# A change to a kernel

A Trainium2 kernel in Tile. Each change is traced through the code before it is run; then its result is given, and at the end why.

## The inputs

From the reference program:

~~~python
kernel_name = 'mk_macaron_d1_jaxref_r8_a7ddfe'
_drawn_inputs = setup_inputs
def setup_inputs(seed: int=0):
    np.random.seed(seed)
    _w = jnp.asarray
    def _L0_attn_setup():
        import jax, jax.numpy as jnp
        import numpy as np
        H = 32
        DN = 128
        DR = 64
        DV = 128
        DQ = DN + DR
        HID = 512
        NEG_INF = -1e+30
        key = jax.random.key(seed)
        k0, k1, k2, k3 = jax.random.split(key, 4)
        B, S = (4, 128)
        hidden_states = jax.random.normal(k0, (B, S, HID), dtype=jnp.float32)
        wq = jax.random.normal(k1, (HID, H * DQ), dtype=jnp.float32) * 0.02
        wkv = jax.random.normal(k2, (HID, H * (DN + DV) + DR), dtype=jnp.float32) * 0.02
        wo = jax.random.normal(k3, (H * DV, HID), dtype=jnp.float32) * 0.02
        return {'hidden_states': hidden_states, 'wq': wq, 'wkv': wkv, 'wo': wo}
    _L0_attn_in = _L0_attn_setup()
    def _L0_ffn_setup():
        import jax, jax.numpy as jnp
        import numpy as np
        BATCH, SEQ, D = (2, 256, 512)
        K, TOPK, RANK = (64, 16, 16)
        ALPHA = 32.0
        SCALING = ALPHA / RANK
        key = jax.random.key(seed)
        k1, k2, k3, k4 = jax.random.split(key, 4)
        x = jax.random.normal(k1, (BATCH, SEQ, D), dtype=jnp.float32)
        A = jax.random.normal(k2, (K, RANK, D), dtype=jnp.float32) * 0.02
        B = jax.random.normal(k3, (K, D, RANK), dtype=jnp.float32) * 0.02
        Wr = jax.random.normal(k4, (K, D), dtype=jnp.float32) * 0.02
        return {'x': x, 'A': A, 'B': B, 'Wr': Wr}
    _L0_ffn_in = _L0_ffn_setup()
    _d = {'L0_attn_hidden_states': _L0_attn_in['hidden_states'], 'L0_attn_wq': _L0_attn_in['wq'], 'L0_attn_wkv': _L0_attn_in['wkv'], 'L0_attn_wo': _L0_attn_in['wo'], 'L0_ffn_A': _L0_ffn_in['A'], 'L0_ffn_B': _L0_ffn_in['B'], 'L0_ffn_Wr': _L0_ffn_in['Wr']}
    _x0 = _d['L0_attn_hidden_states']
    _d['L0_attn_hidden_states'] = jax.random.normal(jax.random.fold_in(jax.random.key(seed), 1), (4, 256, 512), dtype=_x0.dtype)
    del _x0
    return _d
def setup_inputs(seed=0):
    import zlib
    import numpy as np
    out = dict(_drawn_inputs(seed))
    spreads = {}
    factors = {'L0_attn_wq': 4.189, 'L0_ffn_A': 2.73, 'L0_ffn_Wr': 2.896}
    for name, (base, spread) in spreads.items():
        noise = np.random.default_rng([zlib.crc32(name.encode()), seed]).standard_normal(out[name].shape)
        drawn = base * np.exp(spread * noise) if base else spread * noise
        out[name] = jnp.asarray(drawn.astype(out[name].dtype))
    for name, factor in factors.items():
        out[name] = (out[name] * factor).astype(out[name].dtype)
    return out
~~~

## The kernel

This version passes the check below. Parts that the changes do not touch are left out, as marked.

~~~python
from contextlib import ExitStack
import concourse.bass as bass
import concourse.tile as tile
from concourse import mybir
from concourse._compat import with_exitstack
from concourse.masks import make_identity
F32 = mybir.dt.float32
AF = mybir.ActivationFunctionType
ALU = mybir.AluOpType
AX = mybir.AxisListType
P = 128
B, S, D = 4, 256, 512
N = B * S
NT = N // P
DC = D // P
H, DN, DR, DV = 32, 128, 64, 128
DQ = DN + DR
HG = 2
NG = H // HG
E, R = 64, 16
KR = E * R
KC = KR // P
SCALE = DQ ** -0.5
EPS = 1e-5
MASKED = -1e30
TAKEN = -3e38
# ... lines 27 to 38 left out
):
    nc = tc.nc
    const = ctx.enter_context(tc.tile_pool(name="const", bufs=1))
    small = ctx.enter_context(tc.tile_pool(name="small", bufs=4))
    scratch = ctx.enter_context(
        tc.tile_pool(name="scratch", bufs=1, space=bass.MemoryType.DRAM)
    )
    turning = ctx.enter_context(
        tc.tile_pool(name="turning", bufs=3, space=bass.MemoryType.DRAM)
    )
    xscope = ctx.enter_context(ExitStack())
    xpool = xscope.enter_context(tc.tile_pool(name="xop", bufs=1))
    vpool = xscope.enter_context(tc.tile_pool(name="wv", bufs=1))
    ps_mm = ctx.enter_context(tc.tile_pool(name="ps_mm", bufs=5, space=bass.MemoryType.PSUM))
    ps_s = ctx.enter_context(tc.tile_pool(name="ps_s", bufs=1, space=bass.MemoryType.PSUM))
    ps_t = ctx.enter_context(tc.tile_pool(name="ps_t", bufs=2, space=bass.MemoryType.PSUM))
    x = const.tile([P, NT, D], F32, tag="x", name="x")
    def load_x(ts):
        for t in ts:
            nc.sync.dma_start(x[:, t, :], x_in[t * P : (t + 1) * P, :])
    load_x((0, 1))
    wr_sb = const.tile([P, DC, E], F32, tag="wr", name="wr_sb")
    nc.sync.dma_start(wr_sb, wr_t.rearrange("(c p) e -> p c e", p=P))
    ident = const.tile([P, P], F32, tag="ident", name="ident")
    make_identity(nc, ident)
    eps = const.tile([P, 1], F32, tag="eps", name="eps")
    nc.gpsimd.memset(eps, EPS)
    warm = const.tile([P, 1], F32, tag="warm", name="warm")
    nc.scalar.activation(warm, eps, AF.Sqrt)
    zeros = const.tile([P, P], F32, tag="zeros", name="zeros")
    nc.vector.memset(zeros, 0.0)
    idle = ps_s.tile([P, 512], F32, tag="s", name="idle")
    for _ in range(14):
        nc.tensor.matmul(idle[:, 0:P], lhsT=zeros, rhs=zeros, start=True, stop=True)
    def norm_stats(ts, name):
        n = len(ts)
        mv = small.tile([P, n, 2], F32, tag="mv", name=f"mv_{name}")
        for j, t in enumerate(ts):
            st = small.tile([P, nc.vector.BN_STATS_DIM], F32, tag="st", name=f"st_{name}_{t}")
            tc.keep_in_program_order(nc.vector.bn_stats(out=st, in_=x[:, t, :]))
            nc.vector.bn_aggr(out=mv[:, j, :], in_=st)
        std = small.tile([P, n], F32, tag="std", name=f"std_{name}")
        nc.scalar.activation(std, mv[:, :, 1], AF.Sqrt, bias=eps)
        minus = small.tile([P, n], F32, tag="minus", name=f"minus_{name}")
        nc.scalar.mul(minus, mv[:, :, 0], -1.0)
        rstd = small.tile([P, n], F32, tag="rstd", name=f"rstd_{name}")
        nc.vector.reciprocal(rstd, std)
        bias = small.tile([P, n], F32, tag="bias", name=f"bias_{name}")
# ... lines 87 to 89 left out
    def normed(pool, ts, name, made=None):
        made = made or [pool.tile([P, D], F32, tag="xn", name=f"xn_{name}_{t}") for t in ts]
        for t, xn, (rstd, bias) in zip(ts, made, norm_stats(ts, f"{name}_{ts[0]}")):
            nc.scalar.activation(xn, x[:, t, :], AF.Identity, bias=bias, scale=rstd)
        return made
    def turned_x(xn, name):
        pt = ps_t.tile([P, DC, P], F32, tag="pt", name=f"ptx_{name}")
        for c in range(DC):
            nc.tensor.transpose(pt[:, c, :], xn[:, c * P : (c + 1) * P], ident)
        return pt
    STEPS = (
# ... lines 101 to 108 left out
    STEPS_LATE = (
# ... lines 110 to 117 left out
    READS = (
        (0, 0, 0), (1, 1, 0), (0, 1, 0), (0, 1, 1), (1, 1, 1), (0, 0, 1), (1, 0, 0), (1, 1, 2)
    )
    LAST = (3, 4, 5, 6)
    def left_sums(eng, s, a11, a12, a21, a22, *of, pinned=False, between=None):
        s3 = s[3] if len(s) > 3 else a21
        r11, r12, r21, r22 = of or (a11, a12, a21, a22)
        for to, a, b, op in (
            (s[0], r21, r22, ALU.add),
            (s[1], s[0], r11, ALU.subtract),
            (s[2], r12, s[1], ALU.subtract),
            (s3, r11, r21, ALU.subtract),
        ):
# ... lines 131 to 135 left out
        return {"M1": a11, "M2": a12, "M3": s[2], "M4": a22, "M5": s[0], "M6": s[1], "M7": s3}
    def right_sums(eng, t, b11, b12, b21, b22, late=None, pinned=False):
        right, pieces = right_pieces(t, b11, b12, b21, b22)
        late = late or eng
        for piece, on in zip(pieces, (eng, eng, late, late)):
            made = piece(on)
            if pinned:
                tc.keep_in_program_order(made)
                pinned = False
        return right
    def right_pieces(t, b11, b12, b21, b22):
        sums = ((b12, b12, b11), (t[0], b22, b12), (t[1], t[0], b11), (t[2], b21, t[0]))
        pieces = [lambda eng, of=of: eng.tensor_tensor(*of, ALU.subtract) for of in sums]
        return (
            {"M1": b11, "M2": b21, "M3": b22, "M4": t[2], "M5": b12, "M6": t[0], "M7": t[1]},
            pieces,
        )
    def seven(product, read, name, steps=STEPS):
        banks = {}
        for m, b, first, reads in steps:
            if first:
                banks[b] = ps_mm.tile([P, 512], F32, tag="mm", name=f"{name}_{b}")
            product(m, banks[b], first)
            for r in reads:
                read(r, banks[b])
            yield
    def take(steps, n):
        for _ in range(n):
            next(steps, None)
    A_AT = {"M5": 0, "M6": 1, "M7": 2, "M4": 3}
    A_GIVEN = {"M1": (0, 0), "M2": (1, 0), "M3": (1, 1)}
    kept_a = scratch.tile([P, 4, 2, 512], F32, tag="kept_a", name="kept_a")
    kept_b = scratch.tile([P, 4, 4, 256], F32, tag="kept_b", name="kept_b")
    a_v = a_t.rearrange("(c p) k -> p c k", p=P)
    b_v = b_t.rearrange("(c p) d -> p c d", p=P)
    def a_block(k, n):
        return slice(2 * k, 2 * k + 2), slice(512 * n, 512 * n + 512)
    def b_block(k, n):
        return slice(4 * k, 4 * k + 4), slice(256 * n, 256 * n + 256)
    def load_experts(scope, name, side, eng, between):
        pool = scope.enter_context(
            tc.tile_pool(name=f"{name}_w", bufs=1, side=side, reuse_waits="tile")
        )
        b_sb = pool.tile([P, KC, D], F32, tag="b", name=f"b_{name}")
        bt = pool.tile([P, 3, 4, 256], F32, tag="bt", name=f"bt_{name}")
        a_sb = pool.tile([P, DC, KR], F32, tag="a", name=f"a_{name}")
        at = pool.tile([P, 3, 2, 512], F32, tag="at", name=f"at_{name}")
# ... lines 183 to 194 left out
        def keep():
            nc.sync.dma_start(kept_a[:, 0], a_of[1])
            nc.sync.dma_start(kept_a[:, 1:4].rearrange("p t c k -> p (t c k)"), at.rearrange("p t c k -> p (t c k)"))
            nc.sync.dma_start(kept_b[:, 0], b_of[1])
            nc.sync.dma_start(kept_b[:, 1:4].rearrange("p t c d -> p (t c d)"), bt.rearrange("p t c d -> p (t c d)"))
# ... lines 200 to 204 left out
    def load_kept(pool, of, m):
        kept, view, block, shape = (
            (kept_a, a_v, a_block, [P, 2, 512]) if of == "a" else (kept_b, b_v, b_block, [P, 4, 256])
        )
        to = pool.tile(shape, F32, tag=f"{of}_{m}", name=f"{of}_f2_{m}", bufs=1)
        if m in A_GIVEN:
            c, e = block(*A_GIVEN[m])
            nc.sync.dma_start(to, view[:, c, e])
        else:
            nc.sync.dma_start(to, kept[:, A_AT[m]])
        return to
    def ffn(name, pairs, a_sums, b_sums, after, late, aside=None):
        with ExitStack() as scope:
            work = scope.enter_context(
                tc.tile_pool(name=f"{name}_work", bufs=2, side="right", reuse_waits="tile")
            )
            def gates(n, ps):
                sc = work.tile([P, E], F32, tag="sc", name=f"sc_{n}")
                nc.vector.tensor_copy(sc, ps[:, 0:E])
                top = work.tile([P, 8], F32, tag="top", name=f"top_{n}")
                nc.vector.max(out=top, in_=sc)
                left = work.tile([P, E], F32, tag="left", name=f"left_{n}")
# ... lines 227 to 229 left out
                top2 = work.tile([P, 8], F32, tag="top2", name=f"top2_{n}")
                nc.vector.max(out=top2, in_=left)
                left2 = work.tile([P, E], F32, tag="left2", name=f"left2_{n}")
# ... lines 233 to 235 left out
                nmax = work.tile([P, 1], F32, tag="nmax", name=f"nmax_{n}")
# ... lines 237 to 239 left out
                gate = work.tile([P, E], F32, tag="gate", name=f"gate_{n}", bufs=4)
                den = work.tile([P, 1], F32, tag="den", name=f"den_{n}")
# ... lines 242 to 244 left out
                rden = work.tile([P, 1], F32, tag="rden", name=f"rden_{n}")
# ... lines 246 to 248 left out
            def prepare(pair):
# ... lines 250 to 252 left out
                xt = work.tile([P, 2, DC, P], F32, tag="fxT", name=f"fxT_{n}")
# ... lines 254 to 256 left out
                xs = work.tile([P, 4, 2, P], F32, tag="fxs", name=f"fxs_{n}")
# ... lines 258 to 269 left out
                for i, t in enumerate(pair):
                    ps = ps_mm.tile([P, 512], F32, tag="mm", name=f"pr_{name}_{t}")
# ... lines 272 to 281 left out
            def hidden(pair, left, hgs):
                n = f"{name}_{pair[0]}"
                hg = hgs[pair] = work.tile([P, 2, KR], F32, tag="hg", name=f"hg_{n}")
                def product(m, ps, first):
                    for c in range(2):
                        nc.tensor.matmul(
                            ps,
                            lhsT=left[m][:, c, :],
                            rhs=a_right[m][:, c, :],
                            start=first and c == 0,
                            stop=c == 1,
                            skip_group_check=True,
                        )
                def read(r, ps):
                    i, j, adds = READS[r]
                    to = hg[:, i, j * 512 : (j + 1) * 512]
                    if adds == 1:
                        nc.vector.tensor_tensor(to, to, ps, ALU.add)
                    elif adds:
                        nc.vector.tensor_copy(to, ps)
                    else:
                        nc.scalar.copy(to, ps)
# ... lines 304 to 307 left out
            def gated(hg, gate, pinned):
                ek = E // 2
                for j in range(2):
                    for i in range(2):
                        to = hg[:, i, j * 512 : (j + 1) * 512].rearrange("p (e r) -> p e r", r=R)
                        of = gate[i][:, j * ek : (j + 1) * ek].unsqueeze(2)
                        made = nc.gpsimd.tensor_tensor(
                            to, to, of.to_broadcast([P, ek, R]), ALU.mult
                        )
                        if pinned:
                            tc.keep_in_program_order(made)
            def turned(pair, hg):
                n = f"{name}_{pair[0]}"
                hgT = work.tile([P, 2, KC, P], F32, tag="hgT", name=f"hgT_{n}")
                hs = work.tile([P, 3, 4, P], F32, tag="hs", name=f"hs_{n}", bufs=1)
                s1, s2, s4 = (hs[:, i] for i in range(3))
                a11, a12, a21, a22 = (hgT[:, i, j : j + 4] for i in range(2) for j in (0, 4))
                for i, j in ((0, 0), (1, 0), (1, 1), (0, 1)):
                    pool, tag = (ps_t, "pt") if i or j else (ps_s, "s")
                    pt = pool.tile([P, 4, P], F32, tag=tag, name=f"pth_{n}_{i}_{j}")
# ... lines 328 to 344 left out
                def product(m, ps, first):
                    for c in range(4):
                        nc.tensor.matmul(
                            ps[:, 0:256],
                            lhsT=left[m][:, c, :],
                            rhs=b_right[m][:, c, :],
                            start=first and c == 0,
                            stop=c == 3,
                            skip_group_check=True,
                        )
                def read(r, ps):
                    i, j, _ = READS[r]
                    to = x[:, pair[i], j * 256 : (j + 1) * 256]
                    nc.vector.tensor_tensor(to, to, ps[:, 0:256], ALU.add)
# ... lines 359 to 415 left out
    OUTER = {"M1": 0, "M2": 1, "M7": 2, "M4": 3, "M5": 4, "M3": 5, "M6": 6}
    INNER = {"M1": 0, "M2": 1, "M7": 2, "M4": 3, "M5": 4, "M6": 5, "M3": 6}
    xop = [xpool.tile([P, 7, S], F32, tag=f"x{o}", name=f"xop_{o}") for o in range(7)]
    early = [xop[o][:, 6] for o in (6, 5)]
    def inner_sums(o, eng, between=None):
        blocks = [xop[o][:, i] for i in range(4)]
        if o < 2:
            blocks[2] = early[o]
        left_sums(
            eng,
            [xop[o][:, i] for i in (4, 5, 6, 2)],
            *blocks,
            pinned=o > 1,
            between=between,
        )
    def last_outer():
        for of, i in ((early[1], 2), (xop[1][:, 3], 3)):
            tc.keep_in_program_order(
                nc.gpsimd.tensor_tensor(xop[5][:, i], of, xop[6][:, i], ALU.subtract)
            )
# ... lines 436 to 466 left out
    def right_sums_of(p):
        tiles = {}
        def load():
            w = tiles["w"] = opool.tile([P, HG, 512], F32, tag="w", name=f"wo_{p}", bufs=1)
            nc.sync.dma_start(w, wo_v[:, p * HG : (p + 1) * HG, :])
        def one(i):
            w = tiles["w"]
            if i == 0:
                tiles["t"] = opool.tile([P, 3, 256], F32, tag="t", name=f"to_{p}", bufs=1)
            t = [tiles["t"][:, k] for k in range(3)]
            b11, b12, b21, b22 = (
                w[:, k, n * 256 : (n + 1) * 256] for k in range(2) for n in range(2)
            )
            to, a, b = ((b12, b12, b11), (t[0], b22, b12), (t[1], t[0], b11), (t[2], b21, t[0]))[i]
            nc.gpsimd.tensor_tensor(to, a, b, ALU.subtract)
        def keep():
            to = kept_right[p // 4][:, p % 4]
            nc.sync.dma_start(to[:, 0], tiles["w"][:, 0, 256:512])
            nc.sync.dma_start(to[:, 1:4], tiles["t"])
        return load, [lambda i=i: one(i) for i in range(4)], keep
    def two_levels(pool, bufs, name, blocks):
# ... lines 488 to 490 left out
        def made(m):
            t[m] = pool.tile([P, 7, P], F32, tag="w", name=f"{name}_{m}", bufs=bufs)
            right[m] = {n: t[m][:, i] for n, i in inner.items()}
            if m == "M1":
                right["M7"] = right["M1"]
            return t[m]
        def load(m):
            made(m)
            for i, view in enumerate(blocks(*at[m])):
                nc.sync.dma_start(t[m][:, i : i + 3 : 2], view)
        def less(to, a, b):
            return nc.gpsimd.tensor_tensor(to, a, b, ALU.subtract)
        def plain(m):
            return t[m][:, 0:4]
# ... lines 505 to 516 left out
    FIRST_SUMS = ("T", "M1", "M2", "M6o", "M6", "M5", "M3", "M4o")
    weights = {}
    def begin_qk(p):
        weights["qk", p] = two_levels(
            qkpool,
            7,
            f"wqk_{p}",
            lambda k, n: [view[:, 2 * k : 2 * k + 2, p * HG + n, 0:DN] for view in (wq_v, wk_v)],
        )
    def begin_v(k):
        weights["v", k] = two_levels(
            vpool,
            6,
            f"wv_{k}",
            lambda c, n: [wv_v[:, 2 * c : 2 * c + 2, (2 * k + n) * HG + j] for j in range(HG)],
        )
    def load_all(key):
        for m in ("M1", "M5", "M2", "M3"):
            weights[key][1](m)
    def sum_all(key, pinned=False):
        sums = weights[key][2]
        for name in FIRST_SUMS:
            for one in sums[name]:
                made = one()
                if pinned:
                    tc.keep_in_program_order(made)
                    pinned = False
    with ExitStack() as scope:
        experts = load_experts(
            scope, "f1", "right", nc.vector, lambda i: load_x(range(4, NT) if i else (2, 3))
        )
        begin_v(0)
        load_all(("v", 0))
        first_layer = ffn(
# ... lines 551 to 554 left out
            late=True,
            aside=lambda: sum_all(("v", 0), True),
        )
        take(first_layer, 3)
        experts[2]()
    def right_pool(scope, name):
        return scope.enter_context(
            tc.tile_pool(name=name, bufs=2, side="right", reuse_waits="tile")
        )
# ... lines 564 to 569 left out
    mask = pairs.tile([P, 3, P], F32, tag="mask", name="mask", bufs=1)
    nc.gpsimd.memset(mask, 0.0)
    for blk in (0, 2):
        nc.gpsimd.affine_select(
# ... lines 574 to 576 left out
            fill=MASKED,
            base=0,
            pattern=[[-1, P]],
            channel_multiplier=1,
# ... lines 581 to 583 left out
    BLOCK = ((0, 3), (1, 2))
    def chain(*parts):
        for part in parts:
            yield from part
    def make_qk(p):
        if p >= NG:
            return
        right = weights["qk", p][0]
        dst = qks[p] = pairs.tile([P, 4, 2, 512], F32, tag="qk", name=f"qk_{p}")
        def part(blocks, r):
            i, j, _ = READS[r]
            return dst[:, blocks, j, i * S : (i + 1) * S]
        def stage(ms, read, name):
            def product(n, ps, first):
                for i, m in enumerate(ms):
                    nc.tensor.matmul(
                        ps[:, i * S : (i + 1) * S],
                        lhsT=right[m][n],
                        rhs=xop[OUTER[m]][:, INNER[n]],
                        start=first and i == 0,
                        stop=True,
                        skip_group_check=True,
                    )
            def read_all(r, ps):
                read(r, ps[:, 0 : len(ms) * S].rearrange("p (m s) -> p m s", s=S))
            yield from seven(product, read_all, f"pqk_{p}_{name}")
        one, base = slice(1, 2), slice(3, 4)
        def add(to, of, ps):
            nc.vector.tensor_tensor(to, of, ps, ALU.add)
        def m1(r, ps):
            to = part(base, r)
            if READS[r][2]:
                add(to, to, ps)
            else:
                nc.scalar.copy(to, ps)
        def onto_copy(blocks):
            def read(r, ps):
                to = part(blocks, r)
                add(to, to if READS[r][2] else part(base, r).to_broadcast(to.shape), ps)
            return read
        def onto(blocks):
            def read(r, ps):
                to = part(blocks, r)
                add(to, to, ps if ps.shape == to.shape else ps.to_broadcast(to.shape))
            return read
        def m47(r, ps):
            two = part(slice(2, 3), r)
            if READS[r][2]:
                both = part(slice(1, 3), r)
                add(both, both, ps)
            else:
                nc.scalar.copy(part(one, r), ps[:, 0:1])
                add(two, part(base, r), ps[:, 1:2])
            if r in LAST:
                nc.gpsimd.tensor_tensor(part(one, r), part(one, r), two, ALU.add)
        yield from stage(("M1",), m1, "a")
        if p > 0:
# ... lines 641 to 643 left out
        else:
            yield from stage(("M2",), onto_copy(slice(0, 1)), "n")
            yield from stage(("M6",), onto(base), "o")
        yield from stage(("M4", "M7"), m47, "c")
        yield from stage(("M5",), onto(slice(2, 4)), "d")
        if p < 2:
            begin_qk(p + 1)
            load_all(("qk", p + 1))
            sum_all(("qk", p + 1), p == 0)
        yield from stage(("M3",), onto(base), "e")
    vbuf = pairs.tile([P, 6, HG, 512], F32, tag="v", name="vbuf", bufs=1)
    def v_of(p, j, t):
        k, n = divmod(p, 2)
        half, t = divmod(t, 4)
        slot = 2 + 2 * (k % 2) + half if n else half
        return vbuf[:, slot, j, t * P : (t + 1) * P]
    def v_stages(k):
# ... lines 661 to 663 left out
        u = 2 + 2 * (k % 2)
        def stage(ms, read, name, behind=None):
            def product(n, ps, first):
                for i, m in enumerate(ms):
                    for t in range(2):
                        nc.tensor.matmul(
                            ps[:, i * S + t * P : i * S + (t + 1) * P],
                            lhsT=xop[OUTER[m]][:, INNER[n], t * P : (t + 1) * P],
                            rhs=right[m][n],
                            start=first and i == 0 and t == 0,
                            stop=True,
                            skip_group_check=True,
                        )
            def read_all(r, ps):
                i, j, adds = READS[r]
                def part(slots):
                    return vbuf[:, slots, j, i * S : (i + 1) * S]
                of = ps[:, 0 : len(ms) * S].rearrange("p (m s) -> p m s", s=S)
                read(part, adds, of, r)
            yield from seven(product, read_all, f"pv_{k}_{name}")
            if behind is not None:
                behind()
        one, two, second = slice(u, u + 1), slice(u + 1, u + 2), slice(1, 2)
        def add(to, of, ps):
            nc.vector.tensor_tensor(to, of, ps, ALU.add)
        def m1(part, adds, ps, r):
            if adds:
                add(part(one), part(one), ps)
            else:
                nc.scalar.copy(part(one), ps)
        def onto_copy(slots):
            def read(part, adds, ps, r):
                to = part(slots)
                add(to, to if adds else part(one).to_broadcast(to.shape), ps)
            return read
        def onto(slots):
            def read(part, adds, ps, r):
                to = part(slots)
                add(to, to, ps if ps.shape == to.shape else ps.to_broadcast(to.shape))
            return read
        def m47(part, adds, ps, r):
            if adds:
                both = part(slice(1, u + 2, u))
                add(both, both, ps)
            else:
                nc.scalar.copy(part(second), ps[:, 0:1])
                add(part(two), part(one), ps[:, 1:2])
            if r in LAST:
                nc.gpsimd.tensor_tensor(part(second), part(second), part(two), ALU.add)
        return {
            "M1": stage(("M1",), m1, "a", weights["v", k][2]["T3"][0] if k == 1 else None),
            "M2": stage(("M2",), onto_copy(slice(0, 1)), "n"),
            "M6": stage(("M6",), onto(one), "o"),
            "M2M6": stage(("M2", "M6"), onto_copy(slice(0, u + 1, u)), "b"),
            "M4M7": stage(("M4", "M7"), m47, "c"),
            "M5": stage(("M5",), onto(slice(u, u + 2)), "d"),
            "M3": stage(("M3",), onto(one), "e"),
        }
    v_by = {}
# ... lines 723 to 736 left out
    LEFT_AT = {"M1": 0, "M7": 1, "M2": 2, "M4": 3, "M5": 4, "M6": 5, "M3": 6}
    RIGHT_AT = {"M5": 0, "M6": 1, "M7": 2, "M4": 3}
    GIVEN = {"M1": (0, 0), "M2": (1, 0), "M3": (1, 256)}
    kept_left = [
        scratch.tile([P, 4, 7, 512], F32, tag=f"left_{k}", name=f"left_{k}") for k in range(NG // 4)
    ]
    kept_right = [
        scratch.tile([P, 4, 4, 256], F32, tag=f"right_{k}", name=f"right_{k}") for k in range(NG // 4)
    ]
    def keep_first(p):
        nc.sync.dma_start(kept_left[p // 4][:, p % 4, 0], attns[p][:, 0, 0:512])
    def left_sums_of(p):
        tiles = {}
        a11, a21, a12, a22 = (attns[p][:, j, h * 512 : (h + 1) * 512] for j in range(2) for h in range(2))
        eng = nc.vector if p == NG - 1 else nc.gpsimd
        to = kept_left[p // 4][:, p % 4]
        def one(i):
            if i == 0:
                tiles["s"] = hold.tile([P, 3, 512], F32, tag="so", name=f"so_{p}", bufs=1)
            s = [tiles["s"][:, k] for k in range(3)]
            o, a, b, op = (
                (s[0], a21, a22, ALU.add),
                (s[1], s[0], a11, ALU.subtract),
                (s[2], a12, s[1], ALU.subtract),
                (a21, a11, a21, ALU.subtract),
            )[i]
            eng.tensor_tensor(o, a, b, op)
        def keep(parts):
            blocks = attns[p].rearrange("p j (h t) -> p (j h) t", h=2)
            for i in parts:
                nc.sync.dma_start(to[:, i], blocks[:, i] if i < 4 else tiles["s"][:, i - 4])
        return [lambda i=i: one(i) for i in range(4)], keep
    def keep_last(p):
        blocks = attns[p].rearrange("p j (h t) -> p (j h) t", h=2)
        nc.sync.dma_start(kept_left[p // 4][:, p % 4, 2:4], blocks[:, 2:4])
    outer = {}
    OUT_ORDER = ("M1", "M2", "M6", "M5", "M3", "M7", "M4")
    IN_ORDER = ("M1", "M2", "M6", "M5", "M7", "M3", "M4")
    stream = {}
    def out_products():
        operands, tiles = {}, {}
        L_AT = {"M1": 0, "M7": 1, "M2": 2, "M4": 3, "M5": 4, "M6": 5, "M3": 6}
        R_AT = {"M1": 0, "M5": 1, "M2": 2, "M3": 3, "M6": 4, "M7": 5, "M4": 6}
        SUMS = (
            (0, (4, 1, 3, ALU.add)),
            (1, (1, 1, 0, ALU.subtract)),
            (0, (5, 4, 0, ALU.subtract)),
# ... lines 784 to 789 left out
        def from_dram(k, g):
            m, of = OUT_ORDER[k // 4], k % 4
            of_g = slice(2 * g, 2 * g + 2)
            left = kept_left[of][:, of_g, LEFT_AT[m]]
            if m in GIVEN:
                h, d = GIVEN[m]
                h += 8 * of + 4 * g
                return left, wo_v[:, h : h + 3 : 2, d : d + 256]
            return left, kept_right[of][:, of_g, RIGHT_AT[m]]
        def load_first(g, bufs=7):
            of_l, of_r = from_dram(0, g)
            if g == 0:
                free = [
                    qkpool.tile([P, 7, P], F32, tag="w", name=f"o_first_{i}", bufs=bufs)
# ... lines 804 to 814 left out
        def sums_first(g):
            for side, (to, a, b, op) in SUMS:
                for part in tiles[0, g][2:3] if side else tiles[0, g][0:2]:
                    nc.vector.tensor_tensor(part[:, to], part[:, a], part[:, b], op)
                yield
        def load(k, groups=(0, 1)):
            m, of = OUT_ORDER[k // 4], k % 4
            if 0 in groups:
                pool, n = (outer["pool"], 1) if k > 6 and k % 4 == 3 else (stream["pool"], 3)
                tiles[k] = (
                    pool.tile([P, 2, 7, S], F32, tag="l", name=f"ol_{m}_{of}", bufs=n),
                    pool.tile([P, 2, 7, P], F32, tag="r", name=f"or_{m}_{of}", bufs=n),
# ... lines 827 to 832 left out
        def sums(k, groups=slice(0, 2)):
            for side, (to, a, b, op) in SUMS:
                of = tiles[k][side][:, groups]
                nc.vector.tensor_tensor(of[:, :, to], of[:, :, a], of[:, :, b], op)
                yield
        def operand(k, n, g, t):
            cols = slice(t * P, (t + 1) * P)
            if k == 0:
                parts = tiles[0, g]
                return parts[t][:, L_AT[n]], parts[2][:, R_AT[n]]
            left, right = tiles[k]
            return left[:, g, L_AT[n], cols], right[:, g, R_AT[n]]
        def block(i, j):
            return x[:, 4 * i : 4 * i + 4, j * 256 : (j + 1) * 256]
        def read(m, banks):
            if m == "M1":
                y = outer["pool"].tile([P, 4, 256], F32, tag="u", name="yu", bufs=1)
                outer["u"] = y
            else:
                y = outer["pool"].tile([P, 4, 256], F32, tag="y", name=f"y_{m}", bufs=1)
# ... lines 853 to 860 left out
            )
            def add(to, of, more):
                nc.vector.tensor_tensor(to, of, more, ALU.add)
            nc.scalar.copy(y22, acc["M1"])
# ... lines 865 to 888 left out
        def accumulators(k):
            pools = (ps_t, ps_mm, ps_t, ps_s) if k % 8 else 4 * (ps_mm,)
            tags = {ps_t: "pt", ps_mm: "mm", ps_s: "s"}
            return [
                pool.tile([P, 512], F32, tag=tags[pool], name=f"po_{OUT_ORDER[k // 4]}_{i}")
                for i, pool in enumerate(pools)
            ]
# ... lines 896 to 937 left out
    def probs(h, b, by_dma=True):
        n = f"{h}_{b}"
        p, j = divmod(h, HG)
        half, a = divmod(b, 2)
        qT, kT = (qks[p][:, BLOCK[half][j], i, a * S : (a + 1) * S] for i in range(2))
        ps = ps_s.tile([P, 512], F32, tag="s", name=f"ps_{n}")
        nc.tensor.matmul(ps[:, 0:P], lhsT=qT[:, 0:P], rhs=kT[:, 0:P], start=True, stop=True)
        nc.tensor.matmul(ps[:, P : 3 * P], lhsT=qT[:, P : 2 * P], rhs=kT, start=True, stop=True)
        s = work.tile([P, 3 * P], F32, tag="s", name=f"s_{n}", bufs=3)
        least = small.tile([P, 2], F32, tag="least", name=f"least_{n}")
        den = small.tile([P, 2], F32, tag="aden", name=f"aden_{n}")
        rden = small.tile([P, 2], F32, tag="arden", name=f"arden_{n}")
        parts = (slice(0, P), slice(P, 3 * P))
        for i, cols in enumerate(parts):
            nc.vector.tensor_tensor_reduce(
                out=s[:, cols],
                in0=ps[:, cols],
                in1=mask_f[:, cols],
                scale=-SCALE,
                scalar=-TAKEN,
                op0=ALU.add,
                op1=ALU.min,
                accum_out=least[:, i : i + 1],
            )
        yield
        for i, cols in enumerate(parts):
            nc.scalar.activation(
                s[:, cols],
                s[:, cols],
                AF.Exp,
                bias=least[:, i : i + 1],
                scale=-1.0,
                accum_out=den[:, i : i + 1],
            )
        yield
        nc.vector.reciprocal(rden, den)
        if not by_dma:
            for i, cols in enumerate(parts):
                nc.scalar.mul(s[:, cols], s[:, cols], rden[:, i : i + 1])
            pTs[h, b] = s
            return
        pn = ps_t.tile([P, 4, 3, 32], F32, tag="pt", name=f"pn_{n}")
        for i, cols in enumerate(parts):
            nc.scalar.mul(
                pn[:, :, i : 2 * i + 1, :].rearrange("p k t c -> p t k c"),
                s[:, cols].rearrange("p (t k c) -> p t k c", k=4, c=32),
                rden[:, i : i + 1],
            )
        yield
        nc.vector.transpose(s, pn.rearrange("p k t c -> p (k t c)"))
        moved = turning.tile([P, 4, 96], F32, tag="moved", name=f"moved_{n}")
        for q in range(4):
            nc.sync.dma_start(
                moved[:, q].rearrange("(k r) x -> r k x", r=32),
                s[32 * q : 32 * q + 32].rearrange("r (k x) -> r k x", k=4),
            )
        yield
        pT = pTs[h, b] = work.tile([P, 4, 3, 32], F32, tag="pT", name=f"pT_{n}")
        nc.sync.dma_start(pT.rearrange("p q t c -> p (q t c)"), moved.rearrange("p q x -> p (q x)"))
    pTs = {}
    def turn(h, b):
        s = pTs[h, b]
        pt = ps_t.tile([P, 3, 4, 32], F32, tag="pt", name=f"ptp_{h}_{b}")
        for i in range(3):
            nc.tensor.transpose(
                pt[:, i].rearrange("p q c -> p (q c)"), s[:, i * P : (i + 1) * P], ident
            )
        pT = pTs[h, b] = work.tile([P, 4, 3, 32], F32, tag="pT", name=f"pT_{h}_{b}")
        nc.scalar.copy(pT.rearrange("p q t c -> p t q c"), pt)
    def attend(h, b):
        n = f"{h}_{b}"
        p, j = divmod(h, HG)
        if p not in attns:
            attns[p] = hold.tile([P, HG, N], F32, tag="attn", name=f"attn_{p}")
        of = pTs.pop((h, b)).rearrange("p q t c -> p t q c")
        po = ps_t.tile([P, 512], F32, tag="pt", name=f"pa_{n}")
        nc.tensor.matmul(
            po[:, 0 : 2 * P],
            lhsT=v_of(p, j, 2 * b),
            rhs=of[:, 0:2],
            start=True,
            stop=False,
        )
        nc.tensor.matmul(
            po[:, P : 2 * P],
            lhsT=v_of(p, j, 2 * b + 1),
            rhs=of[:, 2:3],
            start=False,
            stop=True,
        )
        nc.scalar.copy(attns[p][:, j, b * S : (b + 1) * S], po[:, 0:S])
# ... lines 1029 to 1036 left out
    def first_products(n):
        for _ in range(n):
            take(first_v, 1)
            take(first_qk, 1)
# ... lines 1041 to 1054 left out
    ENGINES = {EngineType.PE, EngineType.DVE, EngineType.Activation, EngineType.Pool, EngineType.SP}
    FIRST_UNITS = (
# ... lines 1057 to 1065 left out
    Q_SUMS = {
# ... lines 1067 to 1071 left out
    Q_NEXT = {7: ("T", "M1")}
    Q_LOADS = {6: ("M1", "M5"), 7: ("M2", "M3")}
    V_LOADS = {3: ("M1", "M5", "M2"), 5: ("M3",)}
    V_SUMS = ({4: ("T",), 5: ("M1", "M2"), 6: ("M6o",), 7: ("M6",)}, {1: ("T3",), 3: ("M4o",), 5: ("M5",), 6: ("M3",)})
    LEFT_SUMS = ({3: (0, 1), 4: (2, 3)}, {4: (0, 1), 5: (2,), 6: (3,)})
    RIGHT_SUMS = ({1: (0, 1, 2, 3)}, {0: (0, 1), 1: (2, 3)})
    LEFT_STORES = (
# ... lines 1079 to 1082 left out
    def merged(p):
        q = [0.43 * m for m in (1, 2, 2, 1, 1) for _ in range(7)]
        v = [0.89] * 14 if p % 2 else [0.44] * (21 if p < NG - 2 else 14)
        at, out, total = [0, 0.0, 0, 0.0], [], (sum(q), sum(v) * (1 if p < NG - 2 else 1.4))
        while at[0] < len(q) or at[2] < len(v):
            of_v = at[2] < len(v) and (at[0] == len(q) or at[3] / total[1] < at[1] / total[0])
            k, of, i = ("v", v, 2) if of_v else ("q", q, 0)
            cost = of[at[i]]
            out.append((k, cost))
            at[i] += 1
            at[i + 1] += cost
        return out
    units = [(h, b) for h in range(H) for b in range(B)]
    def sums_of(p, unit):
        found = []
        def some(key, names):
            if key in weights:
                for name in names:
                    found.extend(weights[key][2][name])
        if p < NG - 2:
            some(("qk", p + 2), Q_NEXT.get(unit, ()))
        if p > 1:
            some(("v", p // 2 + 1), V_SUMS[p % 2].get(unit, ()))
            some(("qk", p + 1), Q_SUMS.get(unit, ()))
        elif unit == 2:
            some(("qk", 2), ("T3",))
        if p < NG - 1:
            found.extend(lefts[p - 1][0][i] for i in LEFT_SUMS[p % 2].get(unit, ()))
            found.extend(rights[p - 1][1][i] for i in RIGHT_SUMS[p % 2].get(unit, ()))
            if p == NG - 2 and unit == 5:
                found.extend(rights[NG - 2][1])
        elif unit == 4:
            found.extend(rights[NG - 1][1])
        return found
    rights = [right_sums_of(p) for p in range(NG)]
    lefts = {}
    nothing = iter(())
    pending = [nothing]
    def classic(number):
        return number < 8 or number >= 8 * NG - 10
    def written(p, unit, steps, streams, transfers):
        number = 8 * p + unit
        made = probs(*units[number], not classic(number))
        next(made)
        todo = sums_of(p, unit)
        t, done, n = 0.65, 0, len(todo)
        marks = [(2.0, made), (2.4, pending.pop(0)), (2.5, transfers), (3.4, made)]
        if not classic(number):
            marks.append((4.6, made))
        if not classic(number - 2):
            marks.append((3.3, units[number - 2]))
        if classic(number - 1):
            marks += [(1.0, ("turn", *units[number - 1])), (2.2, units[number - 1])]
        if number == 8 * NG - 9:
            marks += [(2.2 + 0.4 * i, streams_o) for i in range(8)]
        marks.sort(key=lambda mark: mark[0])
        pending.append(made)
        def mark(of):
            if of is transfers:
                transfers()
            elif not isinstance(of, tuple):
                take(of, 1)
            elif len(of) == 3:
                turn(*of[1:])
                return 0.33
            else:
                attend(*of)
                return 0.65
            return 0
        for i, (k, cost) in enumerate(steps):
            take(streams[k], 1)
            t += cost
            while done < n and (done + 0.5) / n <= (i + 1) / len(steps):
                todo[done]()
                done += 1
            while marks and marks[0][0] <= t:
                t += mark(marks.pop(0)[1])
        for _, of in marks:
            mark(of)
    def last_transfers(unit):
        load = outer["load"]
        if unit == 1:
            load(2)
        elif unit == 2:
            rights[NG - 1][0]()
        elif unit == 3:
            keep_first(NG - 1)
            load(3, (0,))
        elif unit == 4:
            lefts[NG - 2][1]((0, 2, 3))
        elif unit == 5:
            load(3, (1,))
            lefts[NG - 2][1]((1, 4))
        elif unit == 6:
            load(4)
            rights[NG - 1][2]()
        elif unit == 7:
            lefts[NG - 2][1]((5, 6))
    for p in range(NG):
        last = p == NG - 1
        streams = {"q": make_qk(p + 1), "v": make_v(p), "f": first_qk, "g": first_v}
        if p == NG - 2:
            streams_o = out_products()
        if p == 0:
            for unit in range(HG * B):
                made = probs(*units[unit], False)
                for _ in made:
                    pass
                for k in FIRST_UNITS[unit]:
                    if k in "tb":
                        if unit:
                            (turn if k == "t" else attend)(*units[unit - 1])
                    else:
                        take(streams[k], 1)
            for k in "fgqv":
                take(streams[k], 100)
            written_out.close()
            written_out.enter_context(tc.manual_schedule(engines=ENGINES))
            rights[0][0]()
            continue
        if last:
            xscope.close()
            streaming = ExitStack()
            stream["pool"] = streaming.enter_context(
                tc.tile_pool(name="stream", bufs=3, reuse_waits="tile")
            )
            streams["o"] = streams_o
            outer["load"](1)
            parts = [[("o", 0.44)] * n for n in (6, 6, 6, 5, 5, 5, 6, 6)]
        else:
            steps = merged(p)
            share = sum(cost for _, cost in steps) / 8
            parts, t = [[] for _ in range(8)], 0.0
            for step in steps:
                parts[min(7, int((t + 0.5 * step[1]) / share))].append(step)
                t += step[1]
        for unit in range(HG * B):
            if unit == 2:
                lefts[p - 1] = left_sums_of(p - 1)
            def transfers(p=p, unit=unit):
                if p < NG - 2:
                    if unit == min(Q_LOADS):
                        begin_qk(p + 2)
                    for m in Q_LOADS.get(unit, ()):
                        weights["qk", p + 2][1](m)
                k = p // 2 + 1
                if p % 2 == 0 and 2 * k < NG:
                    if unit == min(V_LOADS):
                        begin_v(k)
                        v_by[k] = v_stages(k)
                    for m in V_LOADS.get(unit, ()):
                        weights["v", k][1](m)
                for back in (1, 2):
                    if p - back >= 0 and not (p == NG - 1 and back == 1):
                        stores = LEFT_STORES[2 if p - back == NG - 3 else (p - back + 1) % 2].get(unit + 8 * (back - 1), ())
                        if stores:
                            lefts[p - back][1](stores)
                if p == NG - 1:
                    last_transfers(unit)
                    return
                if unit == (3 if p == NG - 2 else 4 - p % 2):
                    rights[p - 1][2]()
                if unit == (3 if p == NG - 2 else 5):
                    rights[p][0]()
                if p == NG - 2:
                    if unit == 6:
                        take(streams_o, 1)
                    if unit == 7:
                        rights[NG - 2][2]()
                        take(streams_o, 1)
            if p == NG - 1 and unit == 3:
                for one in lefts[p - 1][0]:
                    one()
            written(p, unit, parts[unit], streams, transfers)
        for k in "qv":
            take(streams[k], 100)
    projecting = streams_o
    take(projecting, 3)
    turn(*units[-1])
    take(projecting, 2)
    attend(*units[-1])
    take(projecting, 4)
    keep_last(NG - 1)
    lefts[NG - 1] = left_sums_of(NG - 1)
    for one in lefts[NG - 1][0]:
        one()
    written_out.close()
    done = 54
    def store(_, pair):
        yield
        for t in pair:
            for d in (slice(0, 256), slice(256, 512)):
                nc.sync.dma_start(out[t * P : (t + 1) * P, d], x[:, t, d])
    second_layer = None
    for step in range(done, 8 * 7 * 7):
        if step == 55:
            lefts[NG - 1][1]((1, 4, 5, 6))
            attention.close()
            outer["pool"] = right_pool(ctx, "outer")
        if step == 14 * 8:
            f2_weights = right_pool(ctx, "f2_w")
            a_right, b_right = {}, {}
            second_layer = ffn(
                "f2",
                [(t, t + 1) for t in range(0, NT, 2)],
                lambda: a_right,
                lambda: b_right,
                after=store,
                late=False,
            )
        if second_layer and step % 28 == 0 and len(a_right) < 7:
            m = ("M1", "M2", "M6", "M5", "M7", "M3", "M4")[len(a_right)]
            a_right[m] = load_kept(f2_weights, "a", m)
        if step in (8 * 7 * 5 + 36, 8 * 7 * 6 + 20):
            next(second_layer)
        take(projecting, 1)
    take(projecting, 1)
    streaming.close()
    late_weights = ctx.enter_context(tc.tile_pool(name="f2_wb", bufs=1, reuse_waits="tile"))
    for m in ("M1", "M2", "M6", "M5", "M7", "M3", "M4"):
        b_right[m] = load_kept(late_weights, "b", m)
    for _ in second_layer:
# ... lines 1305 to 1313 left out
):
    import numpy as np
    import concourse.bacc as bacc
    from concourse.bass_utils import run_bass_kernel_spmd
    given = {
        "x": np.asarray(L0_attn_hidden_states).reshape(N, D),
# ... lines 1320 to 1328 left out
    for name, a in given.items():
        a = np.ascontiguousarray(a)
        arrays[f"in_{name}"] = a
        args.append(
            nc.dram_tensor(f"in_{name}", a.shape, mybir.dt.from_np(a.dtype), kind="ExternalInput").ap()
        )
    args.append(nc.dram_tensor("out_x", (N, D), F32, kind="ExternalOutput").ap())
# ... lines 1336 to 1340 left out
~~~

## The check

Each version is built for the chip and then run in the instruction-level simulator with its race detector on. The run must end, and the outputs must be finite and agree with the reference within bounds. A version can fail by a data race, a semaphore race, a deadlock, NaN or inf, wrong values, a read of memory that it has not written, or a refusal by the build. The simulator fills memory that was never written with NaN and refuses most reads of bytes that still belong to an earlier tile. Tile gives a tile its slot at its first write; tiles of one tag take their slots in the order in which the code first writes them, while other ready work may be reordered; a deadlock over slots is found when the kernel is built. The race detector takes semaphore waits and drains, with what follows from them, as order. Queue order serves between TensorE's matmuls and transposes, except in the row-tile case below; on another engine it does not order a compute instruction's write after an earlier compute instruction's read, whatever the distance. It also counts as data races, when nothing orders them, two engines on one PSUM bank and 32-partition quadrant, reads included; two matmuls from different row tiles of one tiling mode into one bank and quadrant; and two Pool instructions in which different Q7 cores both read or both write the same 16 partitions, the cores being counted from each operand's start partition. A wait on an engine's compute instruction covers its earlier compute instructions. Most reads of SBUF or PSUM bytes last written under another tensor's name are refused, padding included.

## Change 1, to the kernel above

~~~diff
--- before.py
+++ after.py
@@ -1,3 +1,4 @@
+import heapq
 from contextlib import ExitStack
 import concourse.bass as bass
 import concourse.tile as tile
@@ -632,8 +633,8 @@
                 both = part(slice(1, 3), r)
                 add(both, both, ps)
             else:
+                add(two, part(base, r), ps[:, 1:2])
                 nc.scalar.copy(part(one, r), ps[:, 0:1])
-                add(two, part(base, r), ps[:, 1:2])
             if r in LAST:
                 nc.gpsimd.tensor_tensor(part(one, r), part(one, r), two, ALU.add)
         yield from stage(("M1",), m1, "a")
@@ -706,8 +707,8 @@
                 both = part(slice(1, u + 2, u))
                 add(both, both, ps)
             else:
+                add(part(two), part(one), ps[:, 1:2])
                 nc.scalar.copy(part(second), ps[:, 0:1])
-                add(part(two), part(one), ps[:, 1:2])
             if r in LAST:
                 nc.gpsimd.tensor_tensor(part(second), part(second), part(two), ALU.add)
         return {
@@ -1116,49 +1117,54 @@
         return found
     rights = [right_sums_of(p) for p in range(NG)]
     lefts = {}
-    nothing = iter(())
-    pending = [nothing]
+    clock, events = [0.0], []
+    def later(time, what, *of):
+        heapq.heappush(events, (time, len(events) + 1000 * len(order), what, of))
+        order.append(None)
+    order = []
+    def goes_on(time):
+        clock[0] += time
+        while events and events[0][0] <= clock[0]:
+            _, _, what, of = heapq.heappop(events)
+            what(*of)
+    def turn_at(h, b):
+        turn(h, b)
+        clock[0] += 0.33
+    def attend_at(h, b):
+        attend(h, b)
+        clock[0] += 0.65
     def classic(number):
         return number < 8 or number >= 8 * NG - 10
+    EXP, MUL, TURN, BACK, PRODUCT = 1.9, 3.4, 4.9, 8.4, 13.0
+    CLASSIC = 5.6, 6.8
     def written(p, unit, steps, streams, transfers):
         number = 8 * p + unit
-        made = probs(*units[number], not classic(number))
+        unit_of = units[number]
+        t = clock[0]
+        made = probs(*unit_of, not classic(number))
         next(made)
         todo = sums_of(p, unit)
-        t, done, n = 0.65, 0, len(todo)
-        marks = [(2.0, made), (2.4, pending.pop(0)), (2.5, transfers), (3.4, made)]
-        if not classic(number):
-            marks.append((4.6, made))
-        if not classic(number - 2):
-            marks.append((3.3, units[number - 2]))
-        if classic(number - 1):
-            marks += [(1.0, ("turn", *units[number - 1])), (2.2, units[number - 1])]
+        done, n = 0, len(todo)
+        later(t + EXP, take, made, 1)
+        later(t + MUL, take, made, 1)
+        later(t + 2.5, transfers)
+        if classic(number):
+            later(t + CLASSIC[0], turn_at, *unit_of)
+            later(t + CLASSIC[1], attend_at, *unit_of)
+        else:
+            later(t + TURN, take, made, 1)
+            later(t + BACK, take, made, 1)
+            later(t + PRODUCT, attend_at, *unit_of)
         if number == 8 * NG - 9:
-            marks += [(2.2 + 0.4 * i, streams_o) for i in range(8)]
-        marks.sort(key=lambda mark: mark[0])
-        pending.append(made)
-        def mark(of):
-            if of is transfers:
-                transfers()
-            elif not isinstance(of, tuple):
-                take(of, 1)
-            elif len(of) == 3:
-                turn(*of[1:])
-                return 0.33
-            else:
-                attend(*of)
-                return 0.65
-            return 0
+            for i in range(8):
+                later(t + 2.2 + 0.4 * i, take, streams_o, 1)
+        goes_on(0.65)
         for i, (k, cost) in enumerate(steps):
             take(streams[k], 1)
-            t += cost
             while done < n and (done + 0.5) / n <= (i + 1) / len(steps):
                 todo[done]()
                 done += 1
-            while marks and marks[0][0] <= t:
-                t += mark(marks.pop(0)[1])
-        for _, of in marks:
-            mark(of)
+            goes_on(cost)
     def last_transfers(unit):
         load = outer["load"]
         if unit == 1:
@@ -1257,17 +1263,16 @@
         for k in "qv":
             take(streams[k], 100)
     projecting = streams_o
-    take(projecting, 3)
-    turn(*units[-1])
-    take(projecting, 2)
-    attend(*units[-1])
-    take(projecting, 4)
+    done = 45
+    while events:
+        take(projecting, 1)
+        goes_on(0.44)
+        done += 1
     keep_last(NG - 1)
     lefts[NG - 1] = left_sums_of(NG - 1)
     for one in lefts[NG - 1][0]:
         one()
     written_out.close()
-    done = 54
     def store(_, pair):
         yield
         for t in pair:
~~~

### Trace

1. Hunks in order.
 - Import of `heapq`: touches no memory.
 - `m47` in `make_qk`: the vector `add(two, part(base, r), ps[:, 1:2])` now stands before `nc.scalar.copy(part(one, r), ps[:, 0:1])`. Touches one `ps_mm` bank (tag "mm") and `qk` blocks 1, 2, 3.
 - `m47` in `v_stages`: the same swap on `vbuf` slots 1, `u`, `u + 1`.
 - `pending`, `marks` and `mark` give way to `clock`, the heap `events`, `later`, `goes_on`, `turn_at` and `attend_at`. This moves the exps, muls, transposes, `moved` transfers, `pT` loads, turns and products (tags "s", "pt", "moved", "pT", "attn").
 - Tail: the fixed 3 + 2 + 4 projecting steps become `while events`, and `done` is counted from 45 instead of set to 54.

2. First swap. In `make_qk`, `one, base = slice(1, 2), slice(3, 4)` and `two` is block 2. The add writes block 2 from block 3; the copy writes block 1. Do they share bytes? Blocks 1, 2 and 3 are disjoint. Both read one PSUM bank, and two engines reading the same bank × quadrant at once is a collision by the Trainium skill's PSUM page. Tile tracks the pair within the tensor and orders it whichever comes first. The later `nc.gpsimd.tensor_tensor(part(one, r), part(one, r), two, ALU.add)` still follows both. Closed.

3. Second swap. The add writes slot `u + 1` from slot `u`; the copy writes slot 1. With `u = 2 + 2 * (k % 2)` the slots are {3, 2} or {5, 4}, never 1. `part(one)` is not written by the copy. Closed, with the same ordering of the bank.

4. Heap mechanics. The key is `(time, len(events) + 1000 * len(order), what, of)`. Could two entries tie and compare functions? `order` grows by one per call and `events` stays far below 1000, so the second field strictly rises. `order = []` is bound before the first call of `later`. No exception here.

5. Stages of `probs` without `classic`. `next(made)` runs scores and reduce; then EXP +1.9, MUL +3.4 (reciprocal and `pn`), TURN +4.9 (transpose and `moved`), BACK +8.4 (the `pT` load that sets `pTs`), PRODUCT +13.0. Four `take(…, 1)` follow the first `next`, which matches the four yields. `pTs` is set before `attend` pops it. In the classic case EXP and MUL end the generator and set `pTs` at +3.4; the turn is at +5.6 and the product at +6.8. The order inside one unit holds.

6. Slots, middle trip. For even p in the middle, q costs 0.43 × 49 = 21.07 and v costs 0.44 × 21 = 9.24, in all 30.31, or 3.79 a unit. Adding 0.65 for the scores and 0.65 for one attend gives about 5.1. Tag "s" has 3 buffers: unit n's `s` is last read at +4.9, and unit n + 3 writes at about +15.3. "pt" has 2 buffers: `pn` lives from +3.4 to +4.9, and a product between takes the other slot and is read at once by its copy. "moved" lives from +4.9 to +8.4. "pT" lives from +8.4 to +13, shorter than one unit. No slot cycle appears in the printed lines; the default count of "pT" is in an omitted line.

7. `vbuf` in the middle. Unit 5 of an even p attends at +13, before the next p begins at about +15.3. Unit 6 attends about 2.8 into the next p's unit 0, and the old mark was at 3.3 there. Unit 7 attends about 2.8 into unit 1. These are no later than before, so the new scheme does not expose an overwrite there. `make_v` is left out, so the exact stage order is not claimed.

8. First trip of `written`: p = 1, unit 0, number 8. Who turns and attends unit 7, head 1 batch 3? The loop for p = 0 runs `probs(*units[unit], False)` for units 0 to 7, but its turn and product are `(turn if k == "t" else attend)(*units[unit - 1])`. With unit at most 7 that reaches `units[6]` at most, whatever the omitted `FIRST_UNITS` strings hold.

9. The removed code handled that unit at number 8: `if classic(number - 1): marks += [(1.0, ("turn", *units[number - 1])), (2.2, units[number - 1])]`, where `classic(7)` is true. The new `written` schedules only `later(t + PRODUCT, attend_at, *unit_of)` for its own unit. At number 8 `unit_of` is `units[8]`, and `events` starts empty. Could some omitted line attend unit 7? `attend` pops `pTs`, so an unseen attend as well would have raised a KeyError on the second pop in the earlier version. No other call exists.

10. Consequence. `attend(1, 3)` would have written `attns[0][:, 1, 768:1024]` by `nc.scalar.copy(attns[p][:, j, b * S : (b + 1) * S], po[:, 0:S])`. Units 0 to 6 write (0, 0..3) and (1, 0..2), that is all of j = 0 and columns 0:768 of j = 1. Columns 768:1024 of j = 1 are never written.

11. First reader. At p = 1, unit 2, `lefts[0] = left_sums_of(0)`. `LEFT_SUMS[1]` is `{4: (0, 1), 5: (2,), 6: (3,)}`, so at unit 4 `one(0)` issues `(s[0], a21, a22, ALU.add)`. `a22` is `attns[0][:, 1, 512:1024]`, whose upper 256 columns (1 KiB in each of 128 partitions) have no writer under this name. The tile sits in the `hold` pool, opened in omitted lines after the first layer's weight pools. Its bytes either belong to an earlier tile, and the read is refused, or were never written and hold the NaN fill. Later, stores of block 3 read the same bytes.

12. Could a hang in building come first? The untouched `s` of (1, 3) has its last access in the scalar mul, so its "s" slot is released. `pTs[(1, 3)]` merely stays in the dictionary. No wait hangs on the missing product.

13. Last trip. Classic units start at 118. Unit 117 attends at +13, about 8.3 into 118's time, after 118's own product at +6.8; both write different columns of `attns[14]`. Unit 127 attends at +6.8. Its unit spends 0.65 + 6 × 0.44 = 3.29 plus event costs, so at most about 8 tail steps remain and `done` lands near 45 + 8 = 53. `if step == 55` is still reached. The eight `streams_o` takes from number 119 reach +5.0 and may spill into p = 15; the bodies are partly left out and nothing is claimed from them.

14. Weighing. The swaps and the heap order hold. The lost turn and product of unit 7 are certain on every schedule, and are met at p = 1, unit 4, before any tail effect. The forecast is a read of unwritten or foreign bytes of `attns[0]`.

Verdict before the run: it reads memory that it has not written, or goes out of bounds (chance of passing: 3 in 100).

### Result

The version read memory that it had not written, or went out of bounds.

~~~text
RuntimeError: Attempt to read data for sbuf tensor attn_0_1393 (id: 203) accessed memory that's potentially conflicting with
  - bt_f1_124 (line 181, id: 20)
~~~

## Trying a fix

Steps 8 to 11 found it. The message's attn_0_1393 (id 203) is `attns[0]`, whose last 256 columns lost their writer; bt_f1_124 (line 181, id 20) is the first layer's `bt`, the earlier owner of those bytes. The repair must queue unit 7's turn and product.

~~~diff
--- before.py
+++ after.py
@@ -1206,4 +1206,6 @@
             written_out.enter_context(tc.manual_schedule(engines=ENGINES))
             rights[0][0]()
+            later(1.0, turn_at, *units[HG * B - 1])
+            later(2.2, attend_at, *units[HG * B - 1])
             continue
         if last:
~~~

The clock is 0.0 there, so unit 7 is turned and attended inside number 8, as the removed marks did, well before `lefts[0]` reads at unit 4. The main risk is a second fault: in odd trips the first product lands near 2.0 in unit 2, before the transfers at 2.5, which may matter for a reused "attn" slot if a left-out `LEFT_STORES` entry falls there. The tail needs about six steps, so step 55 remains reachable. Chance of passing: 77 in 100.

The patched version passed the check.

The run confirms that queuing unit 7's turn and product cures the fault, with the heap and both swaps kept; the patched version was not run on a chip. The slot risk in the forecast, which guessed at left-out `LEFT_STORES` entries, did not show. No overlap of the change is given up, and no run tested either swap alone. From p = 1 on, `written` queues each unit's own product; units 0 to 6 rest on the left-out `FIRST_UNITS` strings, which the change does not touch.

## Why change 1 failed

The deciding rule comes from the check's description: most reads of SBUF or PSUM bytes last written under another tensor's name are refused. `attend` writes the tile's other columns and so claims the slot, but that does not make the remaining columns readable. Before the change, the marks under `classic(number - 1)` gave them their writer. On a chip, by the code, stale expert sums would stand in for that head and batch in the output projection (not run).

The trace in hindsight. The forecast was right, and steps 8 to 11 reach the cause.

Step 13 is false in "`done` lands near 45 + 8 = 53". Eight steps is the bound without event costs. Unit 126's turn and attend, 0.33 + 0.65, fall inside unit 127, giving 3.29 + 0.98 = 4.27. Unit 127's own turn adds 0.33, so about 5 or 6 tail steps reach 6.8 and `done` is about 50 or 51. Step 55 is still reached, and the patched version passes with this tail unchanged.

Step 11 left open whether the bytes were foreign or unwritten; the result shows foreign ones. It also rested on the unprinted opening of `hold` and, in calling `one(0)` the first reader, on the left-out `LEFT_STORES`. Step 7 is false in "about 2.8 into unit 1": a unit of the odd p that follows lasts 33.53 / 8 + 1.30, about 5.49, so unit 7 attends about 2.4 into unit 1, which is still before the old mark at 3.3. Steps 6 and 7 rested on unprinted "pT" buffers and `make_v`; the passing run met no fault there.

To carry over. When a schedule that finishes the previous unit's work is replaced by one where each unit schedules its own, check the unit at the seam with any loop left in the old form, and name who now does its last stages before the first read.
